# A change to a kernel

A Trainium2 kernel in raw Bass. Each change is traced through the code before it is run; then its result is given, and at the end why.

## The inputs

From the reference program:

~~~python
kernel_name = 'mk_conv_preact_d4_conv_nchw128_r4_c3ca42'
~~~

The reference program's inputs, by name, type and shape:

~~~text
x: float32 [4, 32, 16, 16]
L0_conv_w1: float32 [8, 32]
L0_conv_b1: float32 [8]
L0_conv_bn_gamma: float32 [8]
L0_conv_bn_beta: float32 [8]
L0_conv_bn_mean: float32 [8]
L0_conv_bn_var: float32 [8]
L0_conv_w2: float32 [49, 8]
L0_conv_b2: float32 [49]
L1_conv_conv1_w: float32 [32, 32, 3, 3]
L1_conv_conv1_b: float32 [32]
L1_conv_bn1_g: float32 [32]
L1_conv_bn1_b: float32 [32]
L1_conv_bn1_m: float32 [32]
L1_conv_bn1_v: float32 [32]
L1_conv_off_w: float32 [18, 32, 3, 3]
L1_conv_off_b: float32 [18]
L1_conv_dconv_w: float32 [32, 32, 3, 3]
L1_conv_dconv_b: float32 [32]
L1_conv_bn2_g: float32 [32]
L1_conv_bn2_b: float32 [32]
L1_conv_bn2_m: float32 [32]
L1_conv_bn2_v: float32 [32]
L2_conv_w_d: float32 [5, 32, 32, 1, 9]
L2_conv_w_u: float32 [5, 32, 32, 1, 9]
L2_conv_w_r: float32 [5, 32, 32, 9, 1]
L2_conv_w_l: float32 [5, 32, 32, 9, 1]
L3_conv_gn_weight: float32 [32]
L3_conv_gn_bias: float32 [32]
L3_conv_w1: float32 [64, 32]
L3_conv_b1: float32 [64]
L3_conv_w2: float32 [32, 64]
L3_conv_b2: float32 [32]
~~~

## The kernel

This version passes the check below. Parts that the changes do not touch are left out, as marked.

~~~python
from contextlib import ExitStack
import concourse.bass as bass
from concourse import mybir
F32 = mybir.dt.float32
BF16 = mybir.dt.bfloat16
ALU = mybir.AluOpType
ACT = mybir.ActivationFunctionType
AX = mybir.AxisListType
B, C, H, W = 4, 32, 16, 16
P = B * C
HW = H * W
Q = 32
RANK = 8
K7 = 7
FILTERS = RANK + 1
HALO7 = 8 + K7 - 1
ROWS7 = 11
UNITS7 = 5
HID_BANKS = (1, 2, 0, 1)
TAPS = 9
PAD = H + 2
OFFS = 2 * TAPS * B
NB = 3
STEPS = 20
MAXROLL = 8
YW = 4 * H + 2 * 4 * MAXROLL
Y0 = 4 * MAXROLL
MAPS = 5
ROUND = 12582912.0
KNN = 9
LINE = 96
LINES = 3
G = LINES * B
SPAN = LINE * LINES
VAR, GAMMA, BIAS, MEAN, BETA = (NB * i for i in range(5))
W1R = 5 * NB
GN_W, GN_B, FFN_B2, FFN_B1, OFF_B, EPS, EPS4 = (W1R + RANK * B + i for i in range(7))
NPAR = EPS4 + 1
C_AVG, C_PAIR, C_MAPS, C_BASE, C_IOTA = 0, 128, 256, 256 + MAPS * 20, 256 + MAPS * 20 + 2 * OFFS
NCST = C_IOTA + 16
W_CONV, W_OFF, W_DEF = 0, TAPS * P, TAPS * P + TAPS * OFFS
NW1 = W_DEF + TAPS * P
WARM = (18, 8)
POOL_UNITS = {(2, 1), (4, 1), (6, 1), (8, 0)}
VECTOR_DRAINS = {3, 11, 19, 27, 33, 35}
def rolls(step):
    s = H // 2 ** (5 - step % 5)
    return 4 * s if step // 5 % 2 == 0 else -4 * s
def build(nc, x_d, par_d, ident_d, taps_d, wa_d, wb_d, wc_d, cst_d, sel_d, sel0_d, out_d):
    with ExitStack() as ctx:
        def sb(name, shape, dt=F32):
            return ctx.enter_context(nc.sbuf_tensor(name, shape, dt))
        def sem(name):
            return ctx.enter_context(nc.semaphore(name))
        def view(ap, *dims):
            return bass.AP(ap.tensor, ap.offset, [list(ap.ap[0])] + [list(d) for d in dims])
        ps = ctx.enter_context(nc.psum_tensor("ps", [P, 8, 512], F32))
        par = sb("par", [P, NPAR])
        ident = sb("ident", [P, P])
        cst = sb("cst", [P, NCST])
        sel = sb("sel", [36, KNN * P])
        taps7 = sb("taps7", [P, FILTERS, HALO7, W])
        sel0 = sb("sel0", [3 * Q, RANK * P], BF16)
        zeros = sb("zeros", [P, 512], BF16)
        wa = sb("wa", [P, NW1])
        wband = sb("wband", [P, STEPS, 12, C])
        wc = sb("wc", [P, 4 * P])
        bnstd = sb("bnstd", [P, NB])
        bnscale = sb("bnscale", [P, NB])
        bnrec = sb("bnrec", [P, NB])
        bnshift = sb("bnshift", [P, NB])
        bnt = sb("bnt", [P, NB])
        x0 = sb("x0", [P, HW])
        x1 = sb("x1", [P, HW])
        x2 = sb("x2", [P, HW])
        x3 = sb("x3", [P, HW])
        st6 = sb("st6", [P, 5, 6])
        mv = sb("mv", [P, 5, 2])
        std = sb("std", [P, 5])
        rstd = sb("rstd", [P, 5])
        g0 = sb("g0", [P, HW])
        g0t = sb("g0t", [P, 2, P])
        f0 = sb("f0", [Q, HW])
        fr0 = sb("fr0", [Q, 2, HW])
        fparts = sb("fparts", [3 * Q, HW], BF16)
        hid = sb("hid", [P, RANK, HW])
        prod3 = sb("prod3", [P, 2 * UNITS7, HW])
        prod0 = prod3[:, :, :].rearrange("p (u r) n -> p u r n", r=2)
        acc0 = sb("acc0", [P, 2, HW])
        part0 = sb("part0", [P, 6, HW])
        g1p = sb("g1p", [P, PAD, PAD])
        a1p = sb("a1p", [P, PAD, PAD])
        a1 = sb("a1", [P, HW])
        offs = sb("offs", [OFFS, HW])
        pos = sb("pos", [P, 2, OFFS])
        hats = sb("hats", [P, TAPS, 2, 8, 16])
        mixed = sb("mixed", [P, 2, TAPS * P])
        st = sb("st", [P, 2, 2, B, HW])
        s = sb("s", [P, 2, 2, B, HW])
        r1 = sb("r1", [P, HW])
        nmr = sb("nmr", [P, 1])
        yt = sb("yt", [P, 4, YW])
        ytb = sb("ytb", [P, 4, YW])
        yz = sb("yz", [P, 2, P])
        t3 = sb("t3", [P, HW])
        g3p = sb("g3p", [P, PAD * PAD])
        avp = sb("avp", [P, PAD, PAD])
        maps = sb("maps", [P, MAPS, PAD * PAD])
        sims0 = sb("sims0", [MAPS * B, SPAN + 2 * PAD + 2])
        lap = sb("lap", [P, 3, HW])
        df = sb("df", [P, 2, HW])
        mm = sb("mm", [P, 4])
        kn = sb("kn", [P, SPAN])
        nn = sb("nn", [LINE, KNN, G])
        nc_ = sb("nc_", [LINE, KNN, G])
        pr = sb("pr", [LINE, KNN, G])
        rec = sb("rec", [LINE, KNN, G])
        sim = sb("sim", [LINE, KNN, G])
        ex = sb("ex", [LINE, KNN, G])
        cmp = sb("cmp", [LINE, KNN, KNN, G])
        rank = sb("rank", [LINE, KNN, G])
        keep = sb("keep", [LINE, KNN, G])
        wts = sb("wts", [LINE, KNN, G])
        wn = sb("wn", [LINE, LINES, KNN * B])
        den = sb("den", [LINE, G])
        rden = sb("rden", [LINE, G])
        wc36 = sb("wc36", [36, SPAN])
        acc3 = sb("acc3", [P, 3, 2, HW])
        sum3 = sb("sum3", [P, 2, HW])
        gn = sb("gn", [P, 12])
        gnout = sb("gnout", [P, HW])
        enh = sb("enh", [P, HW])
        hff = sb("hff", [P, 2, HW])
        xe = sb("xe", [P, HW])
        y = sb("y", [P, HW])
        x_loaded, par_loaded, ident_loaded = sem("x_loaded"), sem("par_loaded"), sem("ident_loaded")
        taps_loaded, late_taps_loaded, sel0_loaded = sem("taps_loaded"), sem("late_taps_loaded"), sem("sel0_loaded")
        wa_loaded, band_zeroed, band_loaded = sem("wa_loaded"), sem("band_zeroed"), sem("band_loaded")
        cst_loaded, wc_loaded, stored = sem("cst_loaded"), sem("wc_loaded"), sem("stored")
        v_step, a_step, g_step = sem("v_step"), sem("a_step"), sem("g_step")
        bn_std, zeros_ready = sem("bn_std"), sem("zeros_ready")
        bn_ready, borders_zeroed = sem("bn_ready"), sem("borders_zeroed")
        var_ready, std_ready = sem("var_ready"), sem("std_ready")
        g0_ready, g0_turned, g0t_ready = sem("g0_ready"), sem("g0_turned"), sem("g0t_ready")
        f_done, f_ready, fparts_ready = sem("f_done"), sem("f_ready"), sem("fparts_ready")
        hid_done, hid_ready, filt_done = sem("hid_done"), sem("hid_ready"), sem("filt_done")
        prod0_ready, sum0_ready = sem("prod0_ready"), sem("sum0_ready")
        g1_ready, conv_done, a1_ready = sem("g1_ready"), sem("conv_done"), sem("a1_ready")
        off_done, offs_ready, off_turned = sem("off_done"), sem("offs_ready"), sem("off_turned")
        a1_packed = sem("a1_packed")
        mixed_done, mixed_ready = sem("mixed_done"), sem("mixed_ready")
        pos_ready, dist_ready = sem("pos_ready"), sem("dist_ready")
        absd_ready, hats_ready = sem("absd_ready"), sem("hats_ready")
        prod_v, prod_g = sem("prod_v"), sem("prod_g")
        turned, drained_a, drained_v = sem("turned"), sem("drained_a"), sem("drained_v")
        sampled, r1_ready, x2_ready = sem("sampled"), sem("r1_ready"), sem("x2_ready")
        norm2_ready, nmr_ready = sem("norm2_ready"), sem("nmr_ready")
        y_laid = sem("y_laid")
        y_turned, yz_a, yz_v = sem("y_turned"), sem("yz_a"), sem("yz_v")
        z_done, y_updated, yt_turned = sem("z_done"), sem("y_updated"), sem("yt_turned")
        yt_main, yt_border = sem("yt_main"), sem("yt_border")
        t_laid = sem("t_laid")
        g3_ready, g3p_ready, sq_ready, map_v, map_g = (
            sem("g3_ready"), sem("g3p_ready"), sem("sq_ready"), sem("map_v"), sem("map_g"))
        avg_done, av_ready, lap_ready = sem("avg_done"), sem("av_ready"), sem("lap_ready")
        maps_done, sims0_ready, sims_turned = sem("maps_done"), sem("sims0_ready"), sem("sims_turned")
        kn_ready, kn_turned = sem("kn_ready"), sem("kn_turned")
        nn_ready, sim_ready, ex_ready = sem("nn_ready"), sem("sim_ready"), sem("ex_ready")
        gn_in, gn_paired, gn_var, gn_std = sem("gn_in"), sem("gn_paired"), sem("gn_var"), sem("gn_std")
        wn_ready, wn_turned, wc36_ready = sem("wn_ready"), sem("wn_turned"), sem("wc36_ready")
        wb_done, p3_ready, s3_ready = sem("wb_done"), sem("p3_ready"), sem("s3_ready")
        enh_ready, h_done, h_a, h_v = sem("enh_ready"), sem("h_done"), sem("h_a"), sem("h_v")
        ffn_done, xe_ready, y_ready = sem("ffn_done"), sem("xe_ready"), sem("y_ready")
        def inner(padded):
            return padded[:, 1:1 + H, 1:1 + W]
        def rows(flat):
            return flat.rearrange("p (h w) -> p h w", w=W)
        g3v = g3p[:, :].rearrange("p (h w) -> p h w", w=PAD)
        def to_columns(b, j):
            return (view(x2[Q * b:Q * b + Q, j:j + 1], (4, 4), (W, H)),
                    view(yt[Q * j:Q * j + Q, 0, Y0 + b:Y0 + b + 1], (YW, 4), (4, H)))
        def to_rows(j, i):
            return (view(yt[Q * j:Q * j + Q, 0, Y0 + 4 * i:Y0 + 4 * i + 1], (YW, 4), (16, 4), (1, 4)),
                    view(ytb[Q * i:Q * i + Q, 0, Y0 + 4 * j:Y0 + 4 * j + 1], (16, 4), (YW, 4), (1, 4)))
        def to_image(i, b):
            return (view(ytb[Q * i:Q * i + Q, 0, Y0 + b:Y0 + b + 1], (YW, 4), (4, W)),
                    view(t3[Q * b:Q * b + Q, W * i:W * i + 1], (4 * W, 4), (1, W)))
        MOVES = [(i, j) for i in range(4) for j in range(4)]
        V_MOVES, A_MOVES, G_MOVES = MOVES[0:7], MOVES[7:11], MOVES[11:16]
        def bands(step):
            return yt if step < STEPS // 2 else ytb
        def mirrored(t, z):
            return view(t[:, z, Y0:Y0 + 1], ((3 - 2 * z) * YW, 2), (1, 4 * H))
        BORDERED = [0]
        for n in range(1, STEPS + 1):
            needed = n < STEPS and rolls(n) != 0
            BORDERED.append(BORDERED[-1] + 2 * needed)
        block = ctx.enter_context(nc.Block())
        @block.sync
        def _(sp):
            sp.dma_start(x0[:, :], x_d).then_inc(x_loaded, 16)
            sp.dma_start(par[:, :], par_d).then_inc(par_loaded, 16)
            sp.dma_start(taps7[:, 0:4, :, :], taps_d[:, 0:4, :, :]).then_inc(taps_loaded, 16)
            sp.dma_start(taps7[:, 4:FILTERS, :, :], taps_d[:, 4:FILTERS, :, :]).then_inc(late_taps_loaded, 16)
            sp.dma_start(wa[:, 0:W_DEF], wa_d[:, 0:W_DEF]).then_inc(wa_loaded, 16)
            sp.dma_start(wa[:, W_DEF:NW1], wa_d[:, W_DEF:NW1]).then_inc(wa_loaded, 16)
            sp.wait_ge(band_zeroed, 1)
            for a in range(4):
                sp.dma_start(wband[Q * a:Q * a + Q, :, a:a + TAPS, :], wb_d).then_inc(band_loaded, 16)
            sp.dma_start(wc[:, :], wc_d).then_inc(wc_loaded, 16)
            sp.dma_start(sel[:, :], sel_d).then_inc(wc_loaded, 16)
            sp.wait_ge(y_ready, 1)
            sp.dma_start(out_d, y[:, :]).then_inc(stored, 16)
            sp.wait_ge(stored, 16)
        @block.gpsimd
        def _(g):
            own = [0]
            def step(ins):
                own[0] += 1
                ins.then_inc(g_step, 1)
                g.wait_ge(g_step, own[0])
            for a in range(4):
                part = slice(Q * a, Q * a + Q)
                if a > 0:
                    g.memset(wband[part, :, 0:a, :], 0.0).then_inc(g_step, 1)
                    own[0] += 1
                if a < 3:
                    g.memset(wband[part, :, a + TAPS:12, :], 0.0).then_inc(g_step, 1)
                    own[0] += 1
            g.wait_ge(g_step, own[0])
            g.memset(g1p[:, :, :], 0.0).then_inc(band_zeroed, 1)
            g.memset(a1p[:, :, :], 0.0).then_inc(g_step, 1)
            g.memset(avp[:, :, :], 0.0).then_inc(g_step, 1)
            own[0] += 2
            g.wait_ge(g_step, own[0])
            g.memset(kn[:, :], 1.0).then_inc(g_step, 1)
            g.memset(sims0[:, :], 0.0).then_inc(g_step, 1)
            own[0] += 2
            g.wait_ge(g_step, own[0])
            g.memset(view(cmp[:, 0, 0, :], ((KNN + 1) * G, KNN), (1, G)), 0.0).then_inc(borders_zeroed, 1)
            g.wait_ge(prod0_ready, 3)
            step(g.tensor_tensor(acc0[:, :, :], prod0[:, 1, :, :], prod0[:, 2, :, :], ALU.add))
            step(g.tensor_tensor(part0[:, 2, :], acc0[:, 0, :], acc0[:, 1, :], ALU.add))
            g.tensor_tensor(part0[:, 3, :], part0[:, 1, :], part0[:, 2, :], ALU.add).then_inc(sum0_ready, 1)
            g.wait_ge(a1_ready, 1)
            g.tensor_copy(rows(a1[:, :]), inner(a1p)).then_inc(a1_packed, 1)
            g.wait_ge(cst_loaded, 16)
            g.wait_ge(pos_ready, 1)
            for c in (1, 2):
                for half in range(2):
                    g.tensor_tensor(hats[:, 3 * c:3 * c + 3, half, :, :],
                                    view(pos[:, half, 24 * c:24 * c + 1], (8, 3), (1, 8), (0, 16)),
                                    view(cst[:, C_IOTA:C_IOTA + 1], (0, 3), (0, 8), (1, 16)),
                                    ALU.subtract).then_inc(dist_ready, 1)
            for k, half in sorted(POOL_UNITS):
                g.wait_ge(hats_ready, k // 3 + 1)
                if k >= 2:
                    g.wait_ge(turned, 4 * (k - 1))
                g.tensor_tensor(
                    st[:, k % 2, half, :, :].rearrange("p b (y x) -> p b y x", x=W),
                    view(hats[:, k, half, 0, 0:1], (16, B), (1, H), (0, W)),
                    view(hats[:, k, half, 4, 0:1], (16, B), (0, H), (1, W)), ALU.mult).then_inc(prod_g, 1)
            g.wait_ge(norm2_ready, 1)
            for b, j in G_MOVES:
                src, dst = to_columns(b, j)
                g.tensor_scalar(dst, src, mv[Q * b:Q * b + Q, 2, 0:1], rstd[Q * b:Q * b + Q, 2:3],
                                ALU.subtract, ALU.mult).then_inc(y_laid, 1)
            g.wait_ge(yt_main, 2 * STEPS // 2)
            for i, j in G_MOVES:
                src, dst = to_rows(i, j)
                g.tensor_copy(dst, src).then_inc(y_laid, 1)
            g.wait_ge(yt_main, 2 * STEPS)
            for i, j in G_MOVES:
                src, dst = to_image(i, j)
                g.tensor_copy(dst, src).then_inc(t_laid, 1)
            g.wait_ge(g3p_ready, 1)
            g.tensor_tensor(maps[:, 4, 0:305], g3p[:, 0:305], g3p[:, 19:324], ALU.mult).then_inc(map_g, 1)
            g.wait_ge(av_ready, 1)
            g.tensor_tensor(rows(lap[:, 0, :]), avp[:, 0:H, 1:1 + W], avp[:, 2:2 + H, 1:1 + W],
                            ALU.add).then_inc(g_step, 1)
            g.tensor_tensor(rows(lap[:, 1, :]), avp[:, 1:1 + H, 0:W], avp[:, 1:1 + H, 2:2 + W],
                            ALU.add).then_inc(g_step, 1)
            own[0] += 2
            g.wait_ge(g_step, own[0])
            g.tensor_tensor(lap[:, 2, :], lap[:, 0, :], lap[:, 1, :], ALU.add).then_inc(lap_ready, 1)
            g.wait_ge(p3_ready, 2)
            g.tensor_tensor(acc3[:, 0, :, :], prod3[:, 0:2, :], prod3[:, 2:4, :], ALU.add).then_inc(s3_ready, 1)
            g.wait_ge(enh_ready, 1)
            g.tensor_tensor(xe[:, :], enh[:, :], x3[:, :], ALU.add).then_inc(xe_ready, 1)
        @block.scalar
        def _(a):
            a.dma_start(ident[:, :], ident_d).then_inc(ident_loaded, 16)
            a.dma_start(sel0[:, :], sel0_d).then_inc(sel0_loaded, 16)
            a.dma_start(cst[:, :], cst_d).then_inc(cst_loaded, 16)
            def norm_std(n, eps_col, scale):
                a.wait_ge(var_ready, n + 1)
                a.activation(std[:, n:n + 1], mv[:, n, 1:2], ACT.Sqrt, bias=par[:, eps_col:eps_col + 1],
                             scale=scale).then_inc(std_ready, 1)
            a.wait_ge(par_loaded, 16)
            a.activation(bnstd[:, :], par[:, VAR:VAR + NB], ACT.Sqrt,
                         bias=par[:, EPS:EPS + 1]).then_inc(bn_std, 1)
            norm_std(0, EPS, 1.0)
            a.wait_ge(bn_ready, 1)
            a.wait_ge(f_done, 1)
            a.activation(f0[:, :], ps[0:Q, 0, 0:HW], ACT.Relu, bias=bnshift[0:Q, 0:1],
                         scale=bnscale[0:Q, 0:1]).then_inc(f_ready, 1)
            a.activation(fparts[0:Q, :], ps[0:Q, 0, 0:HW], ACT.Relu, bias=bnshift[0:Q, 0:1],
                         scale=bnscale[0:Q, 0:1]).then_inc(f_ready, 1)
            for i in range(4):
                a.wait_ge(hid_done, i + 1)
                a.activation(hid[:, 2 * i:2 * i + 2, :].rearrange("p r n -> p (r n)"), ps[:, HID_BANKS[i], :],
                             ACT.Copy).then_inc(hid_ready, 1)
            norm_std(1, EPS, 1.0)
            a.wait_ge(borders_zeroed, 1)
            a.wait_ge(conv_done, 1)
            a.activation(inner(a1p), rows(ps[:, 0, 0:HW]), ACT.Relu, bias=bnshift[:, 1:2],
                         scale=bnscale[:, 1:2]).then_inc(a1_ready, 1)
            def mixed_out(n):
                a.wait_ge(mixed_done, n + 1)
                a.activation(mixed[:, n // 3, 384 * (n % 3):384 * (n % 3) + 384], ps[:, 1 + n, 0:384],
                             ACT.Copy).then_inc(mixed_ready, 1)
            def hat(c):
                a.wait_ge(absd_ready, c + 1)
                a.activation(hats[:, 3 * c:3 * c + 3, :, :, :], hats[:, 3 * c:3 * c + 3, :, :, :],
                             ACT.Relu, bias=1.0).then_inc(hats_ready, 1)
# ... lines 326 to 390 left out
        def _(v):
            own = [0]
            def step(ins):
                own[0] += 1
                ins.then_inc(v_step, 1)
                v.wait_ge(v_step, own[0])
            def stats(n, image):
                step(v.bn_stats(st6[:, n, :], image))
                v.bn_aggr(mv[:, n, :], st6[:, n, :]).then_inc(var_ready, 1)
            def rstd_of(n):
                v.wait_ge(std_ready, n + 1)
                step(v.reciprocal(rstd[:, n:n + 1], std[:, n:n + 1]))
            def normed(n, out, image, signal):
                v.wait_ge(var_ready, n + 1)
                rstd_of(n)
                v.tensor_scalar(out, image, mv[:, n, 0:1], rstd[:, n:n + 1], ALU.subtract,
                                ALU.mult).then_inc(signal, 1)
            v.memset(zeros[:, :], 0.0).then_inc(zeros_ready, 1)
            v.wait_ge(x_loaded, 16)
            stats(0, x0[:, :])
            v.wait_ge(par_loaded, 16)
            v.wait_ge(bn_std, 1)
            step(v.reciprocal(bnrec[:, :], bnstd[:, :]))
            step(v.tensor_tensor(bnscale[:, :], bnrec[:, :], par[:, GAMMA:GAMMA + NB], ALU.mult))
            normed(0, g0[:, :], x0[:, :], g0_ready)
            step(v.tensor_tensor(bnt[:, :], par[:, BIAS:BIAS + NB], par[:, MEAN:MEAN + NB], ALU.subtract))
            step(v.tensor_tensor(bnrec[:, :], bnt[:, :], bnscale[:, :], ALU.mult))
            v.tensor_tensor(bnshift[:, :], bnrec[:, :], par[:, BETA:BETA + NB], ALU.add).then_inc(bn_ready, 1)
            v.wait_ge(g0_turned, 1)
            v.tensor_copy(g0t[:, :, :], ps[:, 2, 0:2 * P].rearrange("p (a b) -> p a b", a=2)).then_inc(g0t_ready, 1)
            v.wait_ge(f_ready, 2)
            step(v.tensor_tensor(fr0[:, 0, :], f0[:, :], fparts[0:Q, :], ALU.subtract))
            step(v.tensor_copy(fparts[Q:2 * Q, :], fr0[:, 0, :]))
            step(v.tensor_copy(fr0[:, 1, :], fparts[Q:2 * Q, :]))
            v.tensor_tensor(fparts[2 * Q:3 * Q, :], fr0[:, 0, :], fr0[:, 1, :],
                            ALU.subtract).then_inc(fparts_ready, 1)
            v.wait_ge(filt_done, 1)
            step(v.tensor_tensor(part0[:, 0, :], ps[:, 3, 0:HW], x0[:, :], ALU.add))
            v.wait_ge(hid_ready, 1)
            v.tensor_tensor(prod0[:, 0, 0, :], ps[:, 3, HW:2 * HW], hid[:, 0, :], ALU.mult).then_inc(prod0_ready, 1)
            v.wait_ge(prod0_ready, 1)
            v.tensor_tensor(part0[:, 1, :], part0[:, 0, :], prod0[:, 0, 0, :], ALU.add).then_inc(v_step, 1)
            own[0] += 1
            v.wait_ge(v_step, own[0])
            for i in range(1, 4):
                v.wait_ge(filt_done, i + 1)
                v.wait_ge(hid_ready, i + 1)
                v.tensor_tensor(prod0[:, i, :, :], ps[:, 3 + i, :].rearrange("p (a b) -> p a b", a=2),
                                hid[:, 2 * i - 1:2 * i + 1, :], ALU.mult).then_inc(prod0_ready, 1)
            v.wait_ge(filt_done, UNITS7)
            v.tensor_tensor(prod0[:, 4, 0, :], ps[:, 7, 0:HW], hid[:, RANK - 1, :], ALU.mult).then_inc(prod0_ready, 1)
            v.wait_ge(prod0_ready, UNITS7 - 1)
            step(v.tensor_tensor(part0[:, 4, :], prod0[:, 3, 0, :], prod0[:, 3, 1, :], ALU.add))
            v.wait_ge(sum0_ready, 1)
            step(v.tensor_tensor(part0[:, 5, :], part0[:, 3, :], part0[:, 4, :], ALU.add))
            v.wait_ge(prod0_ready, UNITS7)
            step(v.tensor_tensor(x1[:, :], part0[:, 5, :], prod0[:, 4, 0, :], ALU.add))
            stats(1, x1[:, :])
            v.wait_ge(borders_zeroed, 1)
            normed(1, inner(g1p), rows(x1[:, :]), g1_ready)
            v.wait_ge(off_done, 1)
            v.tensor_scalar(offs[:, :], ps[0:OFFS, 7, 0:HW], par[0:OFFS, OFF_B:OFF_B + 1], None,
                            ALU.add).then_inc(offs_ready, 1)
            v.wait_ge(off_turned, 1)
            v.wait_ge(cst_loaded, 16)
            v.tensor_tensor(pos[:, :, :], ps[:, 7, 0:2 * OFFS].rearrange("p (a b) -> p a b", a=2),
                            cst[:, C_BASE:C_BASE + 2 * OFFS].rearrange("p (a b) -> p a b", a=2),
                            ALU.add).then_inc(pos_ready, 1)
            v.wait_ge(pos_ready, 1)
            for half in range(2):
                v.tensor_tensor(hats[:, 0:3, half, :, :],
                                view(pos[:, half, 0:1], (8, 3), (1, 8), (0, 16)),
                                view(cst[:, C_IOTA:C_IOTA + 1], (0, 3), (0, 8), (1, 16)),
                                ALU.subtract).then_inc(v_step, 1)
                own[0] += 1
            v.wait_ge(v_step, own[0])
            def minus_abs(c):
                if c:
                    v.wait_ge(dist_ready, 2 * c)
                part = hats[:, 3 * c:3 * c + 3, :, :, :]
                v.scalar_tensor_tensor(out=part, in0=part, scalar=-1.0, in1=part, op0=ALU.mult,
                                       op1=ALU.min).then_inc(absd_ready, 1)
            def drain(e):
                k, kb, pair = e // 4, e // 2 % 2, e % 2
                v.wait_ge(turned, e + 1)
                if k >= 2:
                    v.wait_ge(sampled, 2 * (k - 2) + kb + 1)
                v.tensor_copy(s[:, k % 2, kb, 2 * pair:2 * pair + 2, :],
                              ps[:, 1 + e % 6, :].rearrange("p (a b) -> p a b", a=2)).then_inc(drained_v, 1)
# ... lines 480 to 501 left out
            v.wait_ge(r1_ready, 1)
            step(v.tensor_tensor(x2[:, :], x1[:, :], r1[:, :], ALU.add))
            stats(2, x2[:, :])
            v.wait_ge(std_ready, 3)
# ... lines 506 to 513 left out
            for n in range(STEPS):
# ... lines 515 to 519 left out
                for z in range(2):
                    v.wait_ge(z_done, 2 * n + z + 1)
                    v.scalar_tensor_tensor(out=yz[:, z, :], in0=ps[:, z, 0:P], scalar=0.0, in1=yz[:, z, :],
                                           op0=ALU.max, op1=ALU.add).then_inc(y_updated, 1)
                shift = rolls(n + 1) if n + 1 < STEPS else 0
                if shift:
                    for z in range(2):
                        v.wait_ge(yt_turned, 2 * n + z + 1)
                        width = abs(shift)
                        at = Y0 + 4 * H if shift > 0 else Y0 - width
                        frm = 0 if shift > 0 else 4 * H - width
                        v.tensor_scalar(
                            view(bands(n)[:, z, at:at + 1], ((3 - 2 * z) * YW, 2), (1, width)),
# ... lines 533 to 570 left out
            step(v.scalar_tensor_tensor(out=df[:, 1, :], in0=df[:, 0, :], scalar=-1.0, in1=df[:, 0, :],
                                        op0=ALU.mult, op1=ALU.max))
            v.tensor_reduce(mm[:, 0:1], df[:, 1, :], AX.X, ALU.max).then_inc(v_step, 1)
            v.tensor_reduce(mm[:, 1:2], df[:, 1, :], AX.X, ALU.min).then_inc(v_step, 1)
            own[0] += 2
            v.wait_ge(v_step, own[0])
            step(v.tensor_scalar(mm[:, 2:3], mm[:, 0:1], mm[:, 1:2], 1e-8, ALU.subtract, ALU.add))
            step(v.reciprocal(mm[:, 3:4], mm[:, 2:3]))
            step(v.tensor_scalar(df[:, 0, :], df[:, 1, :], mm[:, 1:2], mm[:, 3:4], ALU.subtract, ALU.mult))
            step(v.tensor_scalar(df[:, 1, :], df[:, 0, :], 7.0, ROUND, ALU.mult, ALU.add))
            v.tensor_scalar(view(kn[:, 0:1], (PAD, H), (1, W)), rows(df[:, 1, :]), ROUND - 1.0, float(KNN), ALU.subtract,
                            ALU.min).then_inc(kn_ready, 1)
            v.wait_ge(gn_std, 1)
            step(v.reciprocal(gn[:, 7:8], gn[:, 5:6]))
# ... lines 585 to 587 left out
            v.tensor_scalar(rows(gnout[:, :]), g3v[:, 1:1 + H, 1:1 + W], gn[:, 8:9], gn[:, 9:10],
                            ALU.mult, ALU.subtract).then_inc(v_step, 1)
            own[0] += 1
            v.wait_ge(nn_ready, 1)
            step(v.tensor_scalar(nc_[:, :, :], nn[:, :, :], 1e-12, None, ALU.max))
# ... lines 593 to 601 left out
            for k in range(KNN):
                if k < KNN - 1:
                    v.tensor_tensor(cmp[:, k, k + 1:KNN, :], sim[:, k + 1:KNN, :],
                                    view(sim[:, k, 0:1], (0, KNN - 1 - k), (1, G)), ALU.is_gt).then_inc(v_step, 1)
                    own[0] += 1
                if k:
                    v.tensor_tensor(cmp[:, k, 0:k, :], sim[:, 0:k, :],
                                    view(sim[:, k, 0:1], (0, k), (1, G)), ALU.is_ge).then_inc(v_step, 1)
                    own[0] += 1
            v.wait_ge(v_step, own[0])
            step(v.tensor_reduce(rank[:, :, :], view(cmp[:, 0, 0, 0:1], (KNN * G, KNN), (1, G), (G, KNN)),
                                 AX.X, ALU.add))
# ... lines 614 to 634 left out
            step(v.tensor_tensor(rows(prod3[:, 8, :]), rows(ps[:, 7, 0:HW]),
                                 view(g3p[:, at[8]:at[8] + 1], (PAD, H), (1, W)), ALU.mult))
            v.tensor_tensor(sum3[:, 0, :], prod3[:, 8, :], gnout[:, :], ALU.add).then_inc(v_step, 1)
            own[0] += 1
            v.wait_ge(s3_ready, 1)
            step(v.tensor_tensor(acc3[:, 2, :, :], acc3[:, 0, :, :], acc3[:, 1, :, :], ALU.add))
# ... lines 641 to 650 left out
        def _(t):
            def keep_warm(count, bank):
                for _ in range(count):
                    t.matmul(ps[:, bank, :], zeros[:, 0:P], zeros[:, :], start=True, stop=True)
            t.wait_ge(zeros_ready, 1)
            keep_warm(WARM[0], 7)
            t.wait_ge(ident_loaded, 16)
            t.wait_ge(par_loaded, 16)
            t.wait_ge(g0_ready, 1)
            for i in range(2):
                last = t.transpose(ps[:, 2, P * i:P * i + P], g0[:, P * i:P * i + P], ident[:, :])
            last.then_inc(g0_turned, 1)
            t.matmul(ps[0:Q, 0, 0:HW], par[:, W1R:W1R + RANK * B], g0[:, :], start=True, stop=True).then_inc(f_done, 1)
            def filters(i):
                n = 2 if i < UNITS7 - 1 else 1
                out = ps[:, 3 + i, 0:n * HW].rearrange("p (r y x) -> p r y x", r=n, x=W)
                for half in range(2):
                    lo = 3 if half == 0 else 0
                    y0 = 0 if half == 0 else H - ROWS7
                    last = t.matmul(out[:, :, y0:y0 + ROWS7, :], g0t[:, half, :],
                                    taps7[:, 2 * i:2 * i + n, lo:lo + ROWS7, :],
                                    start=(half == 0), stop=(half == 1), skip_group_check=True)
                last.then_inc(filt_done, 1)
            def spread(i):
                if i == 3:
                    t.wait_ge(hid_ready, 1)
                for j in range(2):
                    r = 2 * i + j
                    last = t.matmul(ps[:, HID_BANKS[i], HW * j:HW * j + HW], sel0[:, P * r:P * r + P], fparts[:, :],
                                    start=True, stop=True)
                last.then_inc(hid_done, 1)
            t.wait_ge(g0t_ready, 1)
            t.wait_ge(taps_loaded, 16)
            filters(0)
            t.wait_ge(fparts_ready, 1)
            t.wait_ge(sel0_loaded, 16)
            for i in range(4):
                spread(i)
            filters(1)
            t.wait_ge(late_taps_loaded, 16)
            for i in range(2, UNITS7):
                filters(i)
            def conv(out, image, col, width):
                for n in range(TAPS):
                    dy, dx = n // 3, n % 3
                    last = t.matmul(out, wa[:, col + width * n:col + width * n + width],
                                    image[:, dy:dy + H, dx:dx + W], start=(n == 0), stop=(n == TAPS - 1))
                return last
            t.wait_ge(hid_ready, 4)
            keep_warm(WARM[1], 1)
            t.wait_ge(wa_loaded, 32)
            t.wait_ge(g1_ready, 1)
            conv(ps[:, 0, 0:HW], g1p, W_CONV, P).then_inc(conv_done, 1)
            t.wait_ge(a1_ready, 1)
            conv(ps[0:OFFS, 7, 0:HW], a1p, W_OFF, OFFS).then_inc(off_done, 1)
            def mix(n):
                half, c = n // 3, n % 3
                t.matmul(ps[:, 1 + n, 0:384], a1[:, P * half:P * half + P],
                         wa[:, W_DEF + 384 * c:W_DEF + 384 * c + 384], start=True, stop=True).then_inc(mixed_done, 1)
            t.wait_ge(a1_packed, 1)
            mix(0)
            mix(1)
            t.wait_ge(offs_ready, 1)
            for half in range(2):
                last = t.transpose(ps[:, 7, OFFS * half:OFFS * half + OFFS], offs[:, P * half:P * half + P],
                                   ident[0:OFFS, 0:OFFS])
            last.then_inc(off_turned, 1)
            for n in range(2, 6):
                mix(n)
            def drained(e):
                v_count = sum(d <= e for d in VECTOR_DRAINS)
                if e in VECTOR_DRAINS:
                    t.wait_ge(drained_v, v_count)
                else:
                    t.wait_ge(drained_a, e + 1 - v_count)
            def turn_hats(k):
                for half in range(2):
                    done = [(i, h) for i in range(k + 1) for h in range(2) if (i, h) <= (k, half)]
                    pool = sum(u in POOL_UNITS for u in done)
                    if (k, half) in POOL_UNITS:
                        t.wait_ge(prod_g, pool)
                    else:
                        t.wait_ge(prod_v, len(done) - pool)
                for kb in range(2):
                    for pair in range(2):
                        e = 4 * k + 2 * kb + pair
                        if e < 6:
                            t.wait_ge(mixed_ready, e + 1)
                        else:
                            drained(e - 6)
                        for i in range(2):
                            for half in range(2):
                                last = t.transpose(ps[:, 1 + e % 6, HW * i + P * half:HW * i + P * half + P],
                                                   st[:, k % 2, half, 2 * pair + i, P * kb:P * kb + P],
                                                   ident[:, :])
                        last.then_inc(turned, 1)
            def sample(k):
                for kb in range(2):
                    for pair in range(2):
                        drained(4 * k + 2 * kb + pair)
                    for b in range(B):
                        col = TAPS * C * b + C * k
                        last = t.matmul(ps[Q * b:Q * b + Q, 0, 0:HW], mixed[:, kb, col:col + C],
                                        s[:, k % 2, kb, b, :], start=(k == 0 and kb == 0),
                                        stop=(k == TAPS - 1 and kb == 1))
                    last.then_inc(sampled, 1)
# ... lines 757 to 761 left out
            def turn_bands(tens, phase):
                t.wait_ge(y_laid, 16 * (phase + 1))
                for z in range(2):
                    for low, band in ((0, z), (64, 3 - z)):
                        last = t.matmul(ps[low:low + 64, 6 + z, 0:P], tens[:, band, Y0:Y0 + 4 * H], ident[:, :],
                                        start=True, stop=True)
                    last.then_inc(y_turned, 1)
            t.wait_ge(r1_ready, 1)
            t.wait_ge(band_loaded, 64)
            for n in range(STEPS):
# ... lines 772 to 775 left out
                def banded(z, k, n=n, src=src, at=at):
                    for low, band, d in ((0, k, k - z), (64, 3 - k, z - k)):
                        last = t.matmul(ps[low:low + 64, z, 0:P], src[:, band, at:at + 64],
                                        wband[:, n, 4 * (1 - d):4 * (1 - d) + 4, :],
                                        start=(k == 0), stop=(k == z + 1))
                    return last
# ... lines 782 to 795 left out
                for z in range(2):
                    t.wait_ge(y_updated, 2 * n + z + 1)
                    last = t.transpose(ps[:, 2 + z, 0:P], yz[:, z, :], ident[:, :])
                    if border:
                        last = t.transpose(ps[:, 4 + z, 0:P], yz[:, z, :], ident[:, :])
                    last.then_inc(yt_turned, 1)
            t.wait_ge(g3_ready, 1)
            t.matmul(ps[:, 0, 0:HW], cst[:, C_AVG:C_AVG + P], g3v[:, 1:1 + H, 1:1 + W],
                     start=True, stop=True).then_inc(avg_done, 1)
            for m, off, ready, count in ((0, 0, sq_ready, 1), (1, 1, map_v, 1), (2, 17, map_v, 2),
                                         (3, 18, map_v, 3), (4, 19, map_g, 1)):
                t.wait_ge(ready, count)
                last = t.matmul(ps[0:20, 1, 0:324 - off], cst[:, C_MAPS + 20 * m:C_MAPS + 20 * m + 20],
                                maps[:, m, 0:324 - off], start=(m == 0), stop=(m == 4), skip_group_check=True)
            last.then_inc(maps_done, 1)
            t.wait_ge(gn_in, 1)
            t.matmul(ps[:, 5, 0:2], cst[:, C_PAIR:C_PAIR + P], gn[:, 0:2], start=True, stop=True).then_inc(gn_paired, 1)
            t.wait_ge(sims0_ready, 1)
            for i in range(LINES):
                for k in range(KNN):
                    at = LINE * i + k // 3 * PAD + k % 3
                    last = t.transpose(ps[0:LINE, 2 + i, 20 * k:20 * k + 20], sims0[:, at:at + LINE],
                                       ident[0:20, 0:20])
            last.then_inc(sims_turned, 1)
            t.wait_ge(kn_ready, 1)
            for i in range(LINES):
                last = t.transpose(ps[0:LINE, 0, P * i:P * i + P], kn[:, LINE * i:LINE * i + LINE], ident[:, :])
            last.then_inc(kn_turned, 1)
            t.wait_ge(wn_ready, 1)
            for i in range(LINES):
                last = t.transpose(ps[0:36, 2, LINE * i:LINE * i + LINE], wn[:, i, :], ident[0:LINE, 0:LINE])
            last.then_inc(wn_turned, 1)
            t.wait_ge(wc36_ready, 1)
# ... lines 829 to 842 left out
def kernel(**inputs):
# ... lines 844 to 849 left out
    def per_channel(a):
        return np.tile(a, B)[:, None]
    def per_map(a):
        return np.concatenate([np.repeat(a, B), np.ones(P - RANK * B, f32)])[:, None]
    def column(a):
        out = np.zeros((P, 1), f32)
        out[:a.size, 0] = a
        return out
    w1 = np.zeros((B, C, RANK, B), f32)
    for b in range(B):
        w1[b, :, :, b] = f['L0_conv_w1'].T
# ... lines 861 to 867 left out
    ] + [w1.reshape(P, RANK * B), per_channel(f['L3_conv_gn_weight']),
         per_channel(f['L3_conv_gn_bias']), per_channel(f['L3_conv_b2']),
         np.tile(f['L3_conv_b1'], 2)[:, None], column(off_b),
# ... lines 871 to 873 left out
    for n in range(8):
        for x in range(W):
            for xo in range(max(0, x - 3), min(W, x + 4)):
                taps[n, x, :, n:n + K7, xo] = filt[::-1, x - xo + 3, :].T
    wa = np.zeros((B, C, NW1), f32)
# ... lines 879 to 894 left out
    part = np.arange(P)
    cst = np.zeros((P, NCST), f32)
    cst[:, C_AVG:C_AVG + P] = (part[:, None] // C == part[None, :] // C) / f32(C)
    cst[:, C_PAIR:C_PAIR + P] = (part[:, None] // 2 == part[None, :] // 2) / f32(2)
    for m in range(MAPS):
        cst[part, C_MAPS + 20 * m + 4 * m + part // C] = 1
    base = np.zeros((P, 2, TAPS, 2, B), f32)
    for half in range(2):
        for k in range(TAPS):
            base[:, half, k, 0, :] = (8 * half + part // W - 1 + k // 3)[:, None]
            base[:, half, k, 1, :] = (part % W - 1 + k % 3)[:, None]
    cst[:, C_BASE:C_BASE + 2 * OFFS] = base.reshape(P, -1)
    cst[:, C_IOTA:C_IOTA + 16] = np.arange(16)
    sel = np.zeros((36, KNN, P), f32)
    for k in range(KNN):
        sel[4 * k + part // C, k, part] = 1
    sel0 = np.zeros((3, RANK * B, RANK, P), f32)
    for r in range(RANK):
        sel0[:, B * r + part // C, r, part] = 1
    arrays = {'x': f['x'].reshape(P, HW), 'par': par, 'ident': np.eye(P, dtype=f32),
              'taps': taps.reshape(P, FILTERS, HALO7, W), 'wa': wa, 'wb': wb, 'wc': wc.reshape(P, -1), 'cst': cst,
              'sel': sel.reshape(36, -1)}
    arrays = {f'in_{k}': np.ascontiguousarray(v, dtype=f32) for k, v in arrays.items()}
    arrays['in_sel0'] = sel0.reshape(3 * Q, -1).astype(ml_dtypes.bfloat16)
    nc = bacc.Bacc("TRN2", target_bir_lowering=False, num_devices=1)
    args = [nc.dram_tensor(k, a.shape, F32 if a.dtype == f32 else BF16, kind="ExternalInput").ap()
            for k, a in arrays.items()]
    out = nc.dram_tensor("out", (P, HW), F32, kind="ExternalOutput").ap()
# ... lines 923 to 926 left out
~~~

## The check

Each version is built for the chip and then run in the instruction-level simulator with its race detector on. The run must end, and the outputs must be finite and agree with the reference within bounds. A version can fail by a data race, a semaphore race, a deadlock, NaN or inf, wrong values, a read of memory that it has not written, or a refusal by the build. The simulator fills memory that was never written with NaN and refuses most reads of bytes that still belong to an earlier tile.

## Change 1, to the kernel above

~~~diff
--- before.py
+++ after.py
@@ -40,7 +40,7 @@
 NCST = C_IOTA + 16
 W_CONV, W_OFF, W_DEF = 0, TAPS * P, TAPS * P + TAPS * OFFS
 NW1 = W_DEF + TAPS * P
-WARM = (18, 8)
+WARM = (12, 6)
 POOL_UNITS = {(2, 1), (4, 1), (6, 1), (8, 0)}
 VECTOR_DRAINS = {3, 11, 19, 27, 33, 35}
 def rolls(step):
@@ -86,8 +86,7 @@
         hid = sb("hid", [P, RANK, HW])
         prod3 = sb("prod3", [P, 2 * UNITS7, HW])
         prod0 = prod3[:, :, :].rearrange("p (u r) n -> p u r n", r=2)
-        acc0 = sb("acc0", [P, 2, HW])
-        part0 = sb("part0", [P, 6, HW])
+        part0 = sb("part0", [P, 8, HW])
         g1p = sb("g1p", [P, PAD, PAD])
         a1p = sb("a1p", [P, PAD, PAD])
         a1 = sb("a1", [P, HW])
@@ -144,7 +143,7 @@
         g0_ready, g0_turned, g0t_ready = sem("g0_ready"), sem("g0_turned"), sem("g0t_ready")
         f_done, f_ready, fparts_ready = sem("f_done"), sem("f_ready"), sem("fparts_ready")
         hid_done, hid_ready, filt_done = sem("hid_done"), sem("hid_ready"), sem("filt_done")
-        prod0_ready, sum0_ready = sem("prod0_ready"), sem("sum0_ready")
+        prod0_ready, fold0_ready, sum0_ready = sem("prod0_ready"), sem("fold0_ready"), sem("sum0_ready")
         g1_ready, conv_done, a1_ready = sem("g1_ready"), sem("conv_done"), sem("a1_ready")
         off_done, offs_ready, off_turned = sem("off_done"), sem("offs_ready"), sem("off_turned")
         a1_packed = sem("a1_packed")
@@ -200,8 +199,11 @@
         def _(sp):
             sp.dma_start(x0[:, :], x_d).then_inc(x_loaded, 16)
             sp.dma_start(par[:, :], par_d).then_inc(par_loaded, 16)
+            sp.dma_start(ident[:, :], ident_d).then_inc(ident_loaded, 16)
             sp.dma_start(taps7[:, 0:4, :, :], taps_d[:, 0:4, :, :]).then_inc(taps_loaded, 16)
+            sp.dma_start(sel0[:, :], sel0_d).then_inc(sel0_loaded, 16)
             sp.dma_start(taps7[:, 4:FILTERS, :, :], taps_d[:, 4:FILTERS, :, :]).then_inc(late_taps_loaded, 16)
+            sp.dma_start(cst[:, :], cst_d).then_inc(cst_loaded, 16)
             sp.dma_start(wa[:, 0:W_DEF], wa_d[:, 0:W_DEF]).then_inc(wa_loaded, 16)
             sp.dma_start(wa[:, W_DEF:NW1], wa_d[:, W_DEF:NW1]).then_inc(wa_loaded, 16)
             sp.wait_ge(band_zeroed, 1)
@@ -238,10 +240,10 @@
             own[0] += 2
             g.wait_ge(g_step, own[0])
             g.memset(view(cmp[:, 0, 0, :], ((KNN + 1) * G, KNN), (1, G)), 0.0).then_inc(borders_zeroed, 1)
-            g.wait_ge(prod0_ready, 3)
-            step(g.tensor_tensor(acc0[:, :, :], prod0[:, 1, :, :], prod0[:, 2, :, :], ALU.add))
-            step(g.tensor_tensor(part0[:, 2, :], acc0[:, 0, :], acc0[:, 1, :], ALU.add))
-            g.tensor_tensor(part0[:, 3, :], part0[:, 1, :], part0[:, 2, :], ALU.add).then_inc(sum0_ready, 1)
+            g.wait_ge(fold0_ready, 2)
+            step(g.tensor_tensor(part0[:, 5, :], part0[:, 1, :], part0[:, 2, :], ALU.add))
+            g.wait_ge(fold0_ready, 3)
+            g.tensor_tensor(part0[:, 6, :], part0[:, 5, :], part0[:, 3, :], ALU.add).then_inc(sum0_ready, 1)
             g.wait_ge(a1_ready, 1)
             g.tensor_copy(rows(a1[:, :]), inner(a1p)).then_inc(a1_packed, 1)
             g.wait_ge(cst_loaded, 16)
@@ -289,9 +291,6 @@
             g.tensor_tensor(xe[:, :], enh[:, :], x3[:, :], ALU.add).then_inc(xe_ready, 1)
         @block.scalar
         def _(a):
-            a.dma_start(ident[:, :], ident_d).then_inc(ident_loaded, 16)
-            a.dma_start(sel0[:, :], sel0_d).then_inc(sel0_loaded, 16)
-            a.dma_start(cst[:, :], cst_d).then_inc(cst_loaded, 16)
             def norm_std(n, eps_col, scale):
                 a.wait_ge(var_ready, n + 1)
                 a.activation(std[:, n:n + 1], mv[:, n, 1:2], ACT.Sqrt, bias=par[:, eps_col:eps_col + 1],
@@ -429,22 +428,22 @@
             v.wait_ge(hid_ready, 1)
             v.tensor_tensor(prod0[:, 0, 0, :], ps[:, 3, HW:2 * HW], hid[:, 0, :], ALU.mult).then_inc(prod0_ready, 1)
             v.wait_ge(prod0_ready, 1)
-            v.tensor_tensor(part0[:, 1, :], part0[:, 0, :], prod0[:, 0, 0, :], ALU.add).then_inc(v_step, 1)
-            own[0] += 1
-            v.wait_ge(v_step, own[0])
-            for i in range(1, 4):
+            v.tensor_tensor(part0[:, 1, :], part0[:, 0, :], prod0[:, 0, 0, :], ALU.add).then_inc(fold0_ready, 1)
+            for i in range(1, UNITS7):
+                n = 2 if i < UNITS7 - 1 else 1
                 v.wait_ge(filt_done, i + 1)
-                v.wait_ge(hid_ready, i + 1)
-                v.tensor_tensor(prod0[:, i, :, :], ps[:, 3 + i, :].rearrange("p (a b) -> p a b", a=2),
-                                hid[:, 2 * i - 1:2 * i + 1, :], ALU.mult).then_inc(prod0_ready, 1)
-            v.wait_ge(filt_done, UNITS7)
-            v.tensor_tensor(prod0[:, 4, 0, :], ps[:, 7, 0:HW], hid[:, RANK - 1, :], ALU.mult).then_inc(prod0_ready, 1)
-            v.wait_ge(prod0_ready, UNITS7 - 1)
-            step(v.tensor_tensor(part0[:, 4, :], prod0[:, 3, 0, :], prod0[:, 3, 1, :], ALU.add))
+                v.wait_ge(hid_ready, min(i + 1, 4))
+                v.tensor_tensor(prod0[:, i, 0:n, :], ps[:, 3 + i, 0:n * HW].rearrange("p (a b) -> p a b", a=n),
+                                hid[:, 2 * i - 1:2 * i - 1 + n, :], ALU.mult).then_inc(prod0_ready, 1)
+                if n == 2:
+                    v.wait_ge(prod0_ready, i + 1)
+                    v.tensor_tensor(part0[:, 1 + i, :], prod0[:, i, 0, :], prod0[:, i, 1, :],
+                                    ALU.add).then_inc(fold0_ready, 1)
+            v.wait_ge(fold0_ready, 4)
             v.wait_ge(sum0_ready, 1)
-            step(v.tensor_tensor(part0[:, 5, :], part0[:, 3, :], part0[:, 4, :], ALU.add))
+            step(v.tensor_tensor(part0[:, 7, :], part0[:, 6, :], part0[:, 4, :], ALU.add))
             v.wait_ge(prod0_ready, UNITS7)
-            step(v.tensor_tensor(x1[:, :], part0[:, 5, :], prod0[:, 4, 0, :], ALU.add))
+            step(v.tensor_tensor(x1[:, :], part0[:, 7, :], prod0[:, 4, 0, :], ALU.add))
             stats(1, x1[:, :])
             v.wait_ge(borders_zeroed, 1)
             normed(1, inner(g1p), rows(x1[:, :]), g1_ready)
@@ -682,11 +681,11 @@
             t.wait_ge(g0t_ready, 1)
             t.wait_ge(taps_loaded, 16)
             filters(0)
+            filters(1)
             t.wait_ge(fparts_ready, 1)
             t.wait_ge(sel0_loaded, 16)
             for i in range(4):
                 spread(i)
-            filters(1)
             t.wait_ge(late_taps_loaded, 16)
             for i in range(2, UNITS7):
                 filters(i)
~~~

### Trace

1. Hunks in order.
 - `WARM` goes from (18, 8) to (12, 6): dummy matmuls into banks 7 and 1.
 - `acc0` is dropped and `part0` grows from 6 to 8 planes.
 - Semaphore `fold0_ready` is new.
 - SP gains the loads of `ident`, `sel0` and `cst`, and the scalar queue loses them.
 - GpSimd now sums `part0` planes 1, 2, 3 into 5 and 6, gated by `fold0_ready`.
 - Vector: the product loop runs i = 1..4, with a fold into `part0[:, 1 + i, :]` after each pair; the final sums use planes 6, 4 and 7.
 - PE: `filters(1)` moves ahead of the `fparts_ready` wait and the `spread` calls.

2. Warm-up. `keep_warm(WARM[0], 7)` reads `zeros` after `zeros_ready` and writes bank 7, whose values are never read: `filters(4)` later opens that bank with `start=(half == 0)`, after it on the same PE. `keep_warm(WARM[1], 1)` stands behind `t.wait_ge(hid_ready, 4)`, so ScalarE has finished both of its bank 1 reads. No semaphore is incremented there, so a smaller count only changes timing.

3. Space. `acc0` was 2 × 256 × 4 = 2048 bytes per partition; two more `part0` planes are 2048 bytes. Net growth is zero. No printed line still names `acc0`. Left-out lines cannot be checked for it.

4. Loads. Does any wait lose its increment? `ident_loaded`, `sel0_loaded` and `cst_loaded` each still receive one DMA of 16, and their waits are for 16. Each has its own semaphore, so the lack of completion order between DMAs, which the Trainium skill's DMA page warns of, does no harm here. `sel0` is BF16 at both ends, so no cast is asked of a hardware-generated DMA.
 Could SP block before issuing them? Its first wait, `sp.wait_ge(band_zeroed, 1)`, comes after all three. GpSimd reaches the increment of `band_zeroed` after its own memsets only. No cycle arises.

5. PE order. `filters(1)` reads `taps7[:, 2:4, 3:14]` and `[:, 2:4, 0:11]`; the first taps DMA covers filters 0 to 3, and `t.wait_ge(taps_loaded, 16)` precedes it. `g0t` is covered by `g0t_ready`. It writes bank 4, all 512 columns, in two overlapping row ranges: rows 0..10 with start, then rows 5..15 without. The start clears the bank's bits, so rows 11..15 overwrite and rows 5..10 add. That is the same group as before, only earlier.
 Bank 4 has no earlier printed user. At that time ScalarE reads bank 0 (`f0`, `fparts`) and Vector may read bank 3; neither is bank 4.

6. Does moving it upset `filt_done`? Issue order is still filters 0, 1, 2, 3, 4, and the tensor page states that matmuls complete in program order, so value i + 1 still means units 0..i are in place. PE then waits for `fparts_ready`, which Vector increments before its first `filt_done` wait, so neither side waits on the other in a circle. `spread` targets banks 1, 2, 0, 1: bank 2 was read by the `g0t` copy (`g0t_ready`), bank 0 by the two ScalarE activations (`f_ready` 2 precedes `fparts_ready`), and the second use of bank 1 waits for `hid_ready` 1.

7. Vector loop, first trip, i = 1: n = 2; waits are `filt_done` 2 and `hid_ready` 2. It reads bank 4 and `hid[:, 1:3, :]`; plane 2 is from ScalarE's activation 1, so value 2 is exact. It writes `prod0[:, 1, 0:2, :]` and raises `prod0_ready` to 2. The wait for `i + 1` = 2 follows, then `part0[:, 2, :]` is written and `fold0_ready` becomes 2.
 Middle trip, i = 2: `hid[:, 3:5]` needs activation 2, hence `hid_ready` 3; `prod0_ready` reaches 3, and plane 3 gives `fold0_ready` 3.
 i = 3: `hid[:, 5:7]` needs activation 3, hence 4; plane 4 gives `fold0_ready` 4.
 Last, i = 4: n = 1, `min(5, 4)` = 4, `hid[:, 7:8, :]`, bank 7 columns 0..255 after `filt_done` 5. Shapes are [128, 1, 256] on all three operands. `prod0_ready` becomes 5 and no fold occurs. One PSUM input each time, which the PSUM page permits for VectorE.

8. The removed `v_step` wait after plane 1: who now orders readers of that plane? Vector no longer reads it. GpSimd does, after `g.wait_ge(fold0_ready, 2)`. Could value 2 arrive without plane 1 being complete? All four increments are on Vector instructions of a queue described as strict FIFO, and the second needs `prod0_ready` 2, from an instruction issued after plane 1. The other increments (3 and 4) come from later folds on the same engine, so value 2 cannot be filled by a different one first. `own[0]` also drops its matching increment, since plane 1 no longer touches `v_step`; that count stays level.

9. GpSimd. Plane 5 = plane 1 + plane 2, inside `step`, which waits on its own `g_step`. Plane 6 = plane 5 + plane 3 waits for `fold0_ready` 3, so both inputs have landed, then `sum0_ready` 1. One `step` fewer lowers `own[0]` and the increments together, so later `g.wait_ge(g_step, own[0])` values still match. Operands are all SBUF.

10. Final sums. `v.wait_ge(fold0_ready, 4)` covers plane 4 and `v.wait_ge(sum0_ready, 1)` covers plane 6. Plane 7 = plane 6 + plane 4 is stepped. Then `prod0_ready` 5 covers `prod0[:, 4, 0, :]`, and `x1` is written.
 Arithmetic: plane 1 holds conv output + `x0` + unit 0's product; planes 2, 3, 4 hold pairs 1–2, 3–4, 5–6; `prod0[:, 4, 0]` holds product 7. All eight products appear once. Only the grouping of float32 additions differs.
 Deadlock? GpSimd needs folds 2 and 3, which Vector makes before it waits for `sum0_ready`. It closes.

11. Later reuse of `prod3`: GpSimd no longer reads `prod0` at this stage, so one cross-engine reader disappears. Vector's own fold reads of `prod0` are finished by the `fold0_ready` 4 wait, and the last read is stepped. `part0` has no other printed user.

12. Weighing: no fault survived on any printed line. The riskiest new access is GpSimd's read of `part0[:, 1, :]` and `part0[:, 2, :]` without the old `v_step` wait, closed by `g.wait_ge(fold0_ready, 2)` with all increments from one in-order engine. The other candidate, the earlier write of bank 4, is closed by `taps_loaded`, `g0t_ready` and the lack of a printed earlier user. The forecast is a pass, with the left-out lines as the remaining doubt.

Verdict before the run: it passes the check (chance of passing: 93 in 100).

### Result

The version passed the check.

## Why change 1 passed

A near version deadlocked:

~~~text
DeadlockException: Deadlock detected!
simulate(): machine quiescent with 43 timeline(s) still parked — deadlock:
  core 0 I-161: parked on SemWait { wait: SyncWait { sync_type: semaphore, id: 119, ant_name: Some("var_ready"), wait_mode: sem_ge_imm, wait_value: Some(2), wait_reg: None }, receive_overhead_ns: 8 }
  core 0 I-444: parked on SemWait { wait: SyncWait { sync_type: semaphore, id: 128, ant_name: Some("hid_ready"), wait_mode: sem_ge_imm, wait_value: Some(5), wait_reg: None }, receive_overhead_ns: 7 }
[cut]
~~~

From that version to this one:

~~~diff
--- before.py
+++ after.py
@@ -433,5 +433,5 @@
                 n = 2 if i < UNITS7 - 1 else 1
                 v.wait_ge(filt_done, i + 1)
-                v.wait_ge(hid_ready, (2 * i + n + 1) // 2)
+                v.wait_ge(hid_ready, min(i + 1, 4))
                 v.tensor_tensor(prod0[:, i, 0:n, :], ps[:, 3 + i, 0:n * HW].rearrange("p (a b) -> p a b", a=n),
                                 hid[:, 2 * i - 1:2 * i - 1 + n, :], ALU.mult).then_inc(prod0_ready, 1)
~~~

One place to break the rewritten Vector loop was its wait on `hid_ready`. ScalarE increments that semaphore once per trip of `for i in range(4)`, so it stops at 4. The loop now makes four trips, i = 1 to 4, and the last has n = 1.

`min(i + 1, 4)` gives 2, 3, 4, 4. The last trip reads only `hid[:, 7:8, :]`, which ScalarE's fourth activation writes, so 4 is exactly enough. The rule comes from the code: a wait may not ask for more increments than are ever made.

The near version asked for `(2 * i + n + 1) // 2`: 2, 3, 4, then (8 + 1 + 1) // 2 = 5. The message shows I-444 parked on `hid_ready` with wait value 5. I-161, parked on `var_ready` at 2, is likely ScalarE's `norm_std(1, EPS, 1.0)`. The second `var_ready` increment comes from `stats(1, x1[:, :])`, which Vector issues only after this loop. The message names neither engine, and the rest of it is cut.

The new sum is ordered too. GpSimd reads planes 1 and 2 after `g.wait_ge(fold0_ready, 2)`, plane 3 after 3; Vector reads plane 4 after its own wait for 4. The pass shows nothing about the chip, which was not run.

The trace in hindsight. The forecast was right. Step 7 decided it: it took the last trip to `min(5, 4)` = 4, with plane 7 written by the fourth activation. It did not total the `hid_ready` increments, and step 12 named the `fold0_ready` read as riskiest instead of this wait. No step that bears on the result is false; step 8's "Vector no longer reads it" is loose, since the old Vector code did not read plane 1 either. Step 8 rested partly on taking strict FIFO on Vector as completion order for `fold0_ready`; the race detector reported nothing there. Steps 3, 5 and 12 left a doubt about left-out lines, such as another use of `acc0`; the pass settles that for the simulator.

To carry over. When a peeled last iteration is folded into a loop, evaluate each wait's formula at the final trip and compare it with the total number of increments the producer makes, here four for `hid_ready`.
